# Respacing of the key projection, squaring and norm steps in the attention loop, earlier input loads, and residual and output DMAs moved to the ScalarE queue with an eight-slot residual ring

A Trainium2 kernel in raw Bass for eight cores, reviewed for correctness before it was run.

## The reference

~~~python
import numpy as np
import jax
import jax.numpy as jnp
def _softmax(x, axis=-1):
    return jax.nn.softmax(x, axis=axis)
def _gelu(x):
    return jax.nn.gelu(x, approximate=True)
def _silu(x):
    return jax.nn.silu(x)
def _sigmoid(x):
    return jax.nn.sigmoid(x)
def _layernorm(x, axis=-1, eps=1e-5):
    m = jnp.mean(x, axis=axis, keepdims=True)
    v = jnp.var(x, axis=axis, keepdims=True)
    return (x - m) / jnp.sqrt(v + eps)
def _scatter_add(tgt, idx, src, axis=0):
    return tgt.at[idx].add(src)
def _segment_sum(src, seg, n):
    return jax.ops.segment_sum(src, seg, n)
kernel_name = 'mk_seq_preln_d1_jaxref_2048_43f538'
def setup_inputs(seed: int = 0):
    np.random.seed(seed)
    _w = jnp.asarray
    def _L0_attn_setup():
        import jax, jax.numpy as jnp
        import numpy as np
        B, S, DIM = (2, 2048, 2048)
        H = 16
        NOPE, ROPE, VD = (128, 64, 128)
        QKD = NOPE + ROPE
        Q_LORA, KV_LORA = (768, 512)
        EPS = 1e-06
        THETA = 10000.0
        def rmsnorm(x, g):
            var = jnp.mean(x * x, axis=-1, keepdims=True)
            return x * jax.lax.rsqrt(var + EPS) * g
        def rope_cos_sin(seq_len, d, dtype=jnp.float32):
            inv_freq = 1.0 / THETA ** (jnp.arange(0, d, 2, dtype=jnp.float32) / d)
            t = jnp.arange(seq_len, dtype=jnp.float32)
            freqs = jnp.outer(t, inv_freq)
            return (jnp.cos(freqs).astype(dtype), jnp.sin(freqs).astype(dtype))
        def apply_rope(x, cos, sin):
            d2 = x.shape[-1] // 2
            x1, x2 = (x[..., :d2], x[..., d2:])
            c = cos[None, :, None, :]
            s = sin[None, :, None, :]
            return jnp.concatenate([x1 * c - x2 * s, x1 * s + x2 * c], axis=-1)
        key = jax.random.key(seed)
        ks = jax.random.split(key, 10)
        def w(k, fan_in, fan_out):
            return jax.random.normal(k, (fan_in, fan_out), jnp.float32) / np.sqrt(fan_in)
        return {'x': jax.random.normal(ks[0], (B, S, DIM), jnp.float32), 'w_dq': w(ks[1], DIM, Q_LORA), 'g_q': jnp.ones((Q_LORA,), jnp.float32), 'w_uq': w(ks[2], Q_LORA, H * QKD), 'w_dkv': w(ks[3], DIM, KV_LORA), 'w_kr': w(ks[4], DIM, ROPE), 'g_kv': jnp.ones((KV_LORA,), jnp.float32), 'w_uk': w(ks[5], KV_LORA, H * NOPE), 'w_uv': w(ks[6], KV_LORA, H * VD), 'w_o': w(ks[7], H * VD, DIM)}
    _L0_attn_in = _L0_attn_setup()
    def _L0_ffn_setup():
        import jax, jax.numpy as jnp
        import numpy as np
        DIM = 2048
        HID = 5632
        ZERO_POINT = 128.0
        def _qlinear(x, wq, scale):
            W = (wq.astype(jnp.float32) - ZERO_POINT) * scale[:, None]
            return jnp.einsum('bsd,hd->bsh', x, W)
        key = jax.random.key(seed)
        ks = jax.random.split(key, 7)
        B, S = (4, 2048)
        sg = jax.random.uniform(ks[1], (HID,)) * (0.02 / np.sqrt(DIM)) + 0.0001
        su = jax.random.uniform(ks[3], (HID,)) * (0.02 / np.sqrt(DIM)) + 0.0001
        sd = jax.random.uniform(ks[5], (DIM,)) * (0.02 / np.sqrt(HID)) + 0.0001
        return {'x': jax.random.normal(ks[0], (B, S, DIM), dtype=jnp.float32), 'wq_gate': jax.random.randint(ks[2], (HID, DIM), 0, 256, dtype=jnp.int32), 's_gate': sg, 'wq_up': jax.random.randint(ks[4], (HID, DIM), 0, 256, dtype=jnp.int32), 's_up': su, 'wq_down': jax.random.randint(ks[6], (DIM, HID), 0, 256, dtype=jnp.int32), 's_down': sd}
    _L0_ffn_in = _L0_ffn_setup()
    _d = {
        "L0_attn_x": _L0_attn_in["x"],
        "L0_attn_w_dq": _L0_attn_in["w_dq"],
        "L0_attn_g_q": _L0_attn_in["g_q"],
        "L0_attn_w_uq": _L0_attn_in["w_uq"],
        "L0_attn_w_dkv": _L0_attn_in["w_dkv"],
        "L0_attn_w_kr": _L0_attn_in["w_kr"],
        "L0_attn_g_kv": _L0_attn_in["g_kv"],
        "L0_attn_w_uk": _L0_attn_in["w_uk"],
        "L0_attn_w_uv": _L0_attn_in["w_uv"],
        "L0_attn_w_o": _L0_attn_in["w_o"],
        "L0_ffn_wq_gate": _L0_ffn_in["wq_gate"],
        "L0_ffn_s_gate": _L0_ffn_in["s_gate"],
        "L0_ffn_wq_up": _L0_ffn_in["wq_up"],
        "L0_ffn_s_up": _L0_ffn_in["s_up"],
        "L0_ffn_wq_down": _L0_ffn_in["wq_down"],
        "L0_ffn_s_down": _L0_ffn_in["s_down"],
    }
    _x0 = _d["L0_attn_x"]
    _d["L0_attn_x"] = jax.random.normal(jax.random.fold_in(jax.random.key(seed), 1), (4, 2048, 2048), dtype=_x0.dtype)
    del _x0
    return _d
def reference(L0_attn_x, L0_attn_w_dq, L0_attn_g_q, L0_attn_w_uq, L0_attn_w_dkv, L0_attn_w_kr, L0_attn_g_kv, L0_attn_w_uk, L0_attn_w_uv, L0_attn_w_o, L0_ffn_wq_gate, L0_ffn_s_gate, L0_ffn_wq_up, L0_ffn_s_up, L0_ffn_wq_down, L0_ffn_s_down):
    def _L0_attn_ref(x, w_dq, g_q, w_uq, w_dkv, w_kr, g_kv, w_uk, w_uv, w_o):
        import jax, jax.numpy as jnp
        import numpy as np
        B, S, DIM = (2, 2048, 2048)
        H = 16
        NOPE, ROPE, VD = (128, 64, 128)
        QKD = NOPE + ROPE
        Q_LORA, KV_LORA = (768, 512)
        EPS = 1e-06
        THETA = 10000.0
        def rmsnorm(x, g):
            var = jnp.mean(x * x, axis=-1, keepdims=True)
            return x * jax.lax.rsqrt(var + EPS) * g
        def rope_cos_sin(seq_len, d, dtype=jnp.float32):
            inv_freq = 1.0 / THETA ** (jnp.arange(0, d, 2, dtype=jnp.float32) / d)
            t = jnp.arange(seq_len, dtype=jnp.float32)
            freqs = jnp.outer(t, inv_freq)
            return (jnp.cos(freqs).astype(dtype), jnp.sin(freqs).astype(dtype))
        def apply_rope(x, cos, sin):
            d2 = x.shape[-1] // 2
            x1, x2 = (x[..., :d2], x[..., d2:])
            c = cos[None, :, None, :]
            s = sin[None, :, None, :]
            return jnp.concatenate([x1 * c - x2 * s, x1 * s + x2 * c], axis=-1)
        b, s, _ = x.shape
        scale = QKD ** (-0.5)
        q = rmsnorm(x @ w_dq, g_q) @ w_uq
        q = q.reshape(b, s, H, QKD)
        q_nope, q_pe = (q[..., :NOPE], q[..., NOPE:])
        kv = rmsnorm(x @ w_dkv, g_kv)
        k_nope = (kv @ w_uk).reshape(b, s, H, NOPE)
        v = (kv @ w_uv).reshape(b, s, H, VD)
        k_pe = (x @ w_kr)[:, :, None, :]
        cos, sin = rope_cos_sin(s, ROPE, x.dtype)
        q_pe = apply_rope(q_pe, cos, sin)
        k_pe = apply_rope(k_pe, cos, sin)
        scores = (jnp.einsum('bqhd,bkhd->bhqk', q_nope, k_nope) + jnp.einsum('bqhd,bkd->bhqk', q_pe, k_pe[:, :, 0, :])) * scale
        causal = jnp.tril(jnp.ones((s, s), bool))
        scores = jnp.where(causal[None, None], scores, jnp.finfo(scores.dtype).min)
        attn = jax.nn.softmax(scores, axis=-1)
        out = jnp.einsum('bhqk,bkhd->bqhd', attn, v).reshape(b, s, H * VD)
        return out @ w_o
    def _L0_ffn_ref(x, wq_gate, s_gate, wq_up, s_up, wq_down, s_down):
        import jax, jax.numpy as jnp
        import numpy as np
        DIM = 2048
        HID = 5632
        ZERO_POINT = 128.0
        def _qlinear(x, wq, scale):
            W = (wq.astype(jnp.float32) - ZERO_POINT) * scale[:, None]
            return jnp.einsum('bsd,hd->bsh', x, W)
        gate = _qlinear(x, wq_gate, s_gate)
        gate = jax.nn.silu(gate)
        up = _qlinear(x, wq_up, s_up)
        return _qlinear(gate * up, wq_down, s_down)
    x = L0_attn_x
    x = x + _L0_attn_ref(_layernorm(x, axis=-1), L0_attn_w_dq, L0_attn_g_q, L0_attn_w_uq, L0_attn_w_dkv, L0_attn_w_kr, L0_attn_g_kv, L0_attn_w_uk, L0_attn_w_uv, L0_attn_w_o)
    x = x + _L0_ffn_ref(_layernorm(x, axis=-1), L0_ffn_wq_gate, L0_ffn_s_gate, L0_ffn_wq_up, L0_ffn_s_up, L0_ffn_wq_down, L0_ffn_s_down)
    return x
~~~

## The kernel before

This version passed the check below.

Parts that the change does not touch are left out, as marked.

~~~python
import math
import numpy as np
import ml_dtypes
import concourse.bass as bass
import concourse.mybir as mybir
from concourse.bass_utils import run_bass_kernel_spmd
F32 = mybir.dt.float32
BF16 = mybir.dt.bfloat16
I32 = mybir.dt.int32
AF = mybir.ActivationFunctionType
ALU = mybir.AluOpType
AX = mybir.AxisListType
S = 2048
DM = 2048
H = 16
NOPE = 128
RD = 64
VD = 128
QL = 768
KVL = 512
HID = 5632
NQ = 1024
NT = 16
SCALE = float(1.0 / math.sqrt(192.0))
LN_EPS = 1e-5
RMS_EPS = 1e-6
MAGIC = 8388608.0
NH = HID // 128
TOP = 229344
BASE = TOP - 201 * 1024
STG = 3
RING = 6
AHEAD = 4
UNITS = 18
NU = H * UNITS
KRING = 3
LOOK = 2
VP = VD + 2
ROOT_BITS = float(0x1FBD1DF5)
C_HI = 6.28125
C_MID = float(np.float32(2 * np.pi - C_HI))
C_LO = float(np.float64(2 * np.pi) - np.float64(C_HI) - np.float64(np.float32(C_MID)))
INV2PI = float(1.0 / (2 * np.pi))
LOG1E4_32 = float(np.log(10000.0) / 32.0)
class Count:
    def __init__(self, nc, name, table):
        self.guard = nc.semaphore(name)
        self.h = self.guard.__enter__()
        self.name, self.table, self.n = name, table, 0
    def up(self, *key, by=1):
        self.n += by
        self.table[(self.name,) + key] = self.n
        return self.h, by
    def dma(self, *key):
        return self.up(*key, by=16)
    def also(self, *key):
# ... lines 57 to 61 left out
class Alloc:
# ... lines 63 to 73 left out
    def sb(self, name, shape, dt, side=None):
        return self.put(name, self.nc.sbuf_tensor("%s__%d" % (name, self.k), shape, dt, side=side))
    def ps(self, name, shape, dt=F32):
        return self.put(name, self.nc.psum_tensor("%s__%d" % (name, self.k), shape, dt))
# ... lines 78 to 83 left out
def dram(nc):
    d = Mem()
    def inp(name, shape, dt=F32):
        return nc.dram_tensor(name, shape, dt, kind="ExternalInput").ap()
# ... lines 88 to 106 left out
    d.y_out = nc.dram_tensor("y", [NQ, DM], F32, kind="ExternalOutput").ap()
    d.x1_scr = nc.dram_tensor("x1_scr", [NQ, DM], F32, kind="Internal").ap()
    return d
def memory(nc):
# ... lines 111 to 160 left out
    m.qr = [at("qr%d" % i, [128, H, 2, 32], BF16, 160 + 2 * i) for i in range(2)]
    m.qrs = [at("qrs%d" % i, [128, H, RD], BF16, 164 + 2 * i) for i in range(2)]
    m.qsq = [at("qsq%d" % i, [128, 512], BF16, 96 + 2 * i) for i in range(2)]
    m.q = at("q", [128, H, NQ], BF16, 136)
    m.qpe = at("qpe", [65, H, NQ], BF16, 168)
    m.kno = [at("kno%d" % i, [128, S], BF16, (108, 112, 132)[i]) for i in range(KRING)]
    m.p = [at("p%d" % i, [128, 512], BF16, 84 + i) for i in range(4)]
    m.po = [at("po%d" % i, [128, 768], BF16, 93 + 1.5 * i) for i in range(2)]
    m.cn = [at("cn%d" % i, [128, 2, 128], BF16, 92 + 0.5 * i) for i in range(2)]
    m.ksq = at("ksq", [128, S], BF16, 120)
    m.kpe_sq = at("kpe_sq", [64, S], BF16, 196)
    m.wuk = [at("wuk%d" % i, [128, 4, 512], BF16, 100 + 4 * i) for i in range(2)]
    m.qn = [at("qn%d" % i, [16, NQ], F32, (116, 88)[i]) for i in range(2)]
    m.wo_last = at("wo_last", [128, DM], BF16, 192)
    m.x1t = [at("x1t%d" % i, [128, DM], F32, 64 + 8 * i) for i in range(2)]
    m.x1r = [at("x1r%d" % i, [128, 512], F32, 64 + 2 * i) for i in range(4)]
    m.y1 = [at("y1%d" % i, [128, 512], F32, 72 + 2 * i) for i in range(4)]
    m.h2 = [at("h2%d" % i, [128, DM], BF16, (80, 196)[i]) for i in range(2)]
    m.gate = [at("gate%d" % i, [128, NQ], BF16, 80 + 2 * i) for i in range(2)]
    m.h2T = at("h2T", [128, 16, NQ], BF16, 84)
    m.ring = [at("ring%d" % i, [128, 2048], BF16, 116 + 4 * i if i < 5 else 192) for i in range(RING)]
    m.act = [at("act%d" % i, [128, NQ], BF16, 2 * i if i < 32 else 136 + 2 * (i - 32)) for i in range(NH)]
    m.sdbc = at("sdbc", [128, DM], F32, 160)
    m.stg = [at("stg%d" % i, [128, 2048], I32, 168 + 8 * i) for i in range(STG)]
    m.ps_h = ps("ps_h", [128, 16, 128], BF16)
    m.ps_kv = ps("ps_kv", [128, 512])
    m.ps_v = [ps("ps_v%d" % i, [128, 512]) for i in range(2)]
    m.ps_cq = ps("ps_cq", [128, 1024])
    m.ps_t = ps("ps_t", [128, 8, 128], BF16)
    al.free("ps_t", "ps_cq", "ps_v1", "ps_v0", "ps_kv", "ps_h")
    m.ps_nq = ps("ps_nq", [128, 1024])
    m.ps_q = [ps("ps_q%d" % i, [128, 512]) for i in range(2)]
# ... lines 193 to 197 left out
    al.free("ps_k1", "ps_k0", "ps_q3", "ps_q2", "ps_q1", "ps_q0", "ps_nq")
    m.ps_x = [None, [ps("ps_x1%d" % i, [128, 512]) for i in range(2)]]
    m.ps_s = [ps("ps_s%d" % i, [128, 512]) for i in range(3)]
    m.ps_x[0] = [ps("ps_x0%d" % i, [128, 512]) for i in range(2)]
# ... lines 202 to 213 left out
class Signals:
    def __init__(self, nc, table):
# ... lines 216 to 218 left out
            return self.every[-1]
        self.pe, self.dve, self.act, self.pool = c("pe_done"), c("dve_done"), c("act_done"), c("pool_done")
        self.pos_in, self.gkv_in, self.small = c("pos_in"), c("gkv_in"), c("small_in")
        self.x_in = [c("x_in%d" % i) for i in range(6)]
        self.xr_in = [c("xr_in%d" % i) for i in range(2)]
        self.wkvr_in = [c("wkvr_in%d" % i) for i in range(4)]
        self.wcq_in = [c("wcq_in%d" % i) for i in range(4)]
        self.wuv_in = c("wuv_in")
        self.wq_in = [c("wq_in%d" % i) for i in range(3)]
        self.wuk_in = [c("wuk_in%d" % i) for i in range(2)]
        self.bound_in = c("bound_in")
        self.wo_in = [c("wo_in%d" % i) for i in range(16)]
        self.x1_out = [c("x1_out0"), c("x1_out1")]
        self.stg_in = [c("stg_in%d" % i) for i in range(STG)]
        self.s_down_in = c("s_down_in")
        self.x1_in = [c("x1_in%d" % i) for i in range(4)]
        self.y_out = [c("y_out%d" % i) for i in range(4)]
    def leave(self):
        for c in reversed(self.every):
            c.guard.__exit__(None, None, None)
def x_slot(n):
    return n % 4 if n < 8 else 4 + n % 2
def kv_bank(m, n):
    return m.ps_v[0] if n < 8 and n % 2 else m.ps_kv
def turned_count(s, n):
    return s.act if n < 8 else s.dve
def head_of(u):
    return u // UNITS
PARTS = ((0,), (1, 7), (2, 6), (3, 5), (4,))
def slot_of(u):
    return 0 if u % UNITS < 5 else 1
def parts_of(u):
    r = u % UNITS
    if r < 5:
        return [(b, 64 * b) for b in PARTS[r]]
# ... lines 254 to 256 left out
def pass_of(u):
    return 2 * head_of(u) + slot_of(u)
def is_masked(u):
    return not 5 <= u % UNITS < 13
def is_odd(u):
    return is_masked(u) and len(parts_of(u)) == 2 and parts_of(u)[0][1] % 128 == 64
def score_columns(u):
    return [parts_of(u)[0][1], 0][:len(parts_of(u))]
def p_columns(u):
    return [320, 64] if is_odd(u) else score_columns(u)
def p_index(u):
    odd = sum(is_odd(r) for r in range(UNITS))
    n = sum(is_odd(r) == is_odd(u) for r in range(u % UNITS))
    return head_of(u) * odd + n if is_odd(u) else head_of(u) * (UNITS - odd) + n
def p_tile(m, u):
    return m.po[p_index(u) % 2] if is_odd(u) else m.p[p_index(u) % 4]
def p_before(u):
    ring = 2 if is_odd(u) else 4
    for w in range(u - 1, -1, -1):
        if is_odd(w) == is_odd(u) and p_index(w) == p_index(u) - ring:
            return w
    return None
def value_steps(u):
    steps = []
    for (kc, q0), p0 in zip(parts_of(u), p_columns(u)):
        for c in range(3, q0 // 128 - 1, -1):
            steps.append((is_masked(u) and c == q0 // 128, kc, c, p0 + 128 * c - q0))
    return sorted(steps, key=lambda x: x[0])
def key_step(u):
    h, r = head_of(u), u % UNITS
    return (h + LOOK, (r - 2) // 4) if h < H - LOOK and r in (2, 6, 10, 14) else None
def norm_step(u):
    return head_of(u) + LOOK if u % UNITS == 17 and head_of(u) < H - LOOK else None
def ctx_done(u):
    r = u % UNITS
    return 4 * head_of(u) + (3, 4, 16, 17).index(r) if r in (3, 4, 16, 17) else None
def ctx_turn(u):
    return ctx_done(u - 2) if u >= 2 else None
def ctx_bank(m, k):
    return m.ps_x[k // 2 % 2][k % 2]
def ctx_rows(m, k):
    return ctx_bank(m, k)[:, 0:2 * (VD + 1)].rearrange("p (c f) -> p c f", c=2)
def ctx_columns(m, k):
    return ctx_bank(m, k)[:, 260:388].bitcast(BF16)
def sync_program(e, d, m, s):
    def rows(n):
        src = d.x_oth if n < 8 else d.x_own
        e.dma_start(out=m.x[x_slot(n)][:, :], in_=src[(n % 8) * 128:(n % 8 + 1) * 128, :]).then_inc(*s.x_in[x_slot(n)].dma(n))
    rows(0)
    e.dma_start(out=m.pos[:, :], in_=d.pos).then_inc(*s.pos_in.dma("positions"))
    e.wait_ge(*s.x_in[0].at(0))
    rows(1)
    e.dma_start(out=m.gkv[:, :], in_=d.g_kv_b).then_inc(*s.gkv_in.dma("g kv"))
    for n in range(2, NT):
        if n < 4:
            e.wait_ge(*s.wkvr_in[2 * n - 3].at("kvr"))
        elif n < 8:
            e.wait_ge(*s.act.at("h", n - 4))
        elif n >= 10:
            e.wait_ge(*s.act.at("h", n - 2))
        rows(n)
        if n == 5:
            for out_t, in_t in ((m.second[:, :], d.second), (m.gq[:, :], d.g_q_b),
                                (m.sgate_c[:, :], d.s_gate_t), (m.sup_c[:, :], d.s_up_t)):
                e.dma_start(out=out_t, in_=in_t).then_inc(*s.small.dma("constants"))
    for h in range(H):
        e.wait_ge(*s.dve.at("bound", h))
        e.dma_start(out=m.qpe[64:65, h, :], in_=m.bnd[h:h + 1, :]).then_inc(*s.bound_in.dma(h))
    sync_second(e, d, m, s)
def gpsimd_program(e, d, m, s):
    pool = s.pool
    e.iota(m.invfr[:, :], [[1, 32]], base=0, channel_multiplier=0,
           allow_small_or_imprecise_dtypes=True).then_inc(*pool.up("iota freq"))
    e.iota(m.idif[:, :], [[-1, 128]], base=0, channel_multiplier=1,
           allow_small_or_imprecise_dtypes=True).then_inc(*pool.up("iota identity"))
    e.iota(m.mdif[:, :], [[1, 64]], base=0, channel_multiplier=-1,
           allow_small_or_imprecise_dtypes=True).then_inc(*pool.up("iota mask"))
    e.wait_ge(*s.x_in[0].at(0))
    for i in range(4):
        e.dma_start(out=m.wkvr[:, 4 * i:4 * i + 4, :], in_=d.w_kvr[:, 4 * i:4 * i + 4, :]).then_inc(*s.wkvr_in[i].dma("kvr"))
    e.wait_ge(*s.pe.at("kv", 0))
    for i in range(4):
        e.dma_start(out=m.wcq[:, 4 * i:4 * i + 4, :], in_=d.w_cq[:, 4 * i:4 * i + 4, :]).then_inc(*s.wcq_in[i].dma("cq"))
    e.wait_ge(*s.pe.at("kv", 5))
    e.dma_start(out=m.wuv[:, :, :], in_=d.w_uv).then_inc(*s.wuv_in.dma("uv"))
    e.wait_ge(*s.pe.at("projected", NT - 1))
    e.dma_start(out=m.wq[0][:, :, :], in_=d.w_uq_pe).then_inc(*s.wq_in[0].dma("pe"))
    e.dma_start(out=m.wq[1][:, :, :], in_=d.w_uq_no[0, :, :, :]).then_inc(*s.wq_in[1].dma("no", 0))
    e.wait_ge(*s.pe.at("v", 63))
    e.dma_start(out=m.wq[2][:, :, :], in_=d.w_uq_no[1, :, :, :]).then_inc(*s.wq_in[2].dma("no", 1))
    e.memset(m.v[:, :, :, VD:VP], 1.0).then_inc(*pool.up("ones column"))
    qa = m.qa[:, :, :].rearrange("p (h two) f -> p h two f", two=2)
    qb = m.qb[:, :, :].rearrange("p (h two) f -> p h two f", two=2)
    for t in range(8):
        b = t % 2
        e.wait_ge(*s.dve.at("q products", t))
# ... lines 353 to 358 left out
    for g in range(2):
        e.dma_start(out=m.wuk[g][:, :, :], in_=d.w_uk[g, :, :, :]).then_inc(*s.wuk_in[g].dma(g))
    e.wait_ge(*s.pe.at("q", 2 * H - 1))
    for po in m.po:
        e.memset(po[:, 0:64], 0.0).then_inc(*pool.up("zeros"))
        e.memset(po[:, 256:320], 0.0).then_inc(*pool.up("zeros"))
    for i in range(NU):
        if is_masked(i):
# ... lines 367 to 374 left out
            e.tensor_tensor(p, p, mask, ALU.mult).then_inc(*pool.up("masked", i))
        h = head_of(i)
        if i % UNITS == 8:
            if h:
                e.wait_ge(*s.pe.at("values", h * UNITS - 1))
                e.dma_start(out=m.wo_sb[:, h - 1, :], in_=d.w_o[(h - 1) * 128:h * 128, :]).then_inc(*s.wo_in[h - 1].dma("o"))
            if h == H - 1:
                e.wait_ge(*s.pe.at("scores", 14 * UNITS - 1))
                e.dma_start(out=m.wo_last[:, :], in_=d.w_o[h * 128:(h + 1) * 128, :]).then_inc(*s.wo_in[h].dma("o"))
            if h in (4 - LOOK, 8 - LOOK):
                g = 2 if h == 4 - LOOK else 3
                e.wait_ge(*s.pe.at("k", 4 * g - 5, 3))
                e.dma_start(out=m.wuk[g % 2][:, :, :], in_=d.w_uk[g, :, :, :]).then_inc(*s.wuk_in[g % 2].dma(g))
    gpsimd_second(e, d, m, s)
def tensor_program(t, d, m, s):
# ... lines 390 to 401 left out
    def project_kv(n, c0=0, c1=16):
        if c0 == 0:
            t.wait_ge(*s.dve.at("hT", n))
            t.wait_ge(*s.act.at("hT", n))
            if n >= 2:
                t.wait_ge(*s.dve.at("kv", n - 2 if n < 9 else n - 1))
        if n == 0:
            t.wait_ge(*s.wkvr_in[c0 // 4].at("kvr"))
        for c in range(c0, c1):
            i = t.matmul(kv_bank(m, n)[:, :], m.hT[n % 2][:, c, :], m.wkvr[:, c, 0:KVL], start=(c == 0), stop=(c == 15))
        if c1 == 16:
            i.then_inc(*pe.up("kv", n))
    def project_rest(n):
        hT = m.hT[n % 2]
# ... lines 416 to 428 left out
    def turn_kv(n):
        t.wait_ge(*s.dve.at("kv", n))
        t.wait_ge(*s.dve.at("k rotated", n))
        if n > 8:
# ... lines 433 to 435 left out
        for c in range(4):
            t.transpose(m.ps_t[:, c, :], m.kvn[n % 2][:, c * 128:(c + 1) * 128], m.iden[:, :])
        t.transpose(m.ps_t[0:64, 4, :], m.kvn[n % 2][:, KVL:KVL + RD], m.iden[:, :]).then_inc(*pe.up("kv turned", n))
    def turn_cq(n):
        t.wait_ge(*s.dve.at("cq", n))
# ... lines 441 to 502 left out
    def turn_queries(n):
# ... lines 504 to 506 left out
        else:
            t.wait_ge(*s.dve.at("k pe max", 1))
        rows = m.qr[n % 2][:, :, :, :].rearrange("p h two f -> p h (two f)")
        for h in range(H):
# ... lines 511 to 533 left out
    def query_norms(h):
        for n in range(2):
            t.wait_ge(*s.act.at("q squares", h, n))
            if h == 0:
                t.wait_ge(*s.dve.at("k pe max", 0))
            elif h == 8:
                t.wait_ge(*s.act.at("q length", 0))
# ... lines 541 to 561 left out
    def project_keys(h, n, out):
        g = h // 4
        if h % 4 == 0 and n == 0:
            t.wait_ge(*s.wuk_in[g % 2].at(g))
        for c in range(4):
# ... lines 567 to 575 left out
    def first_norms(j):
        if j == 4:
            t.wait_ge(*s.dve.at("k max", 0))
        key_norms(j // 4, j % 4, m.ps_k[1][:, :])
    for h in range(8, H):
# ... lines 581 to 600 left out
    for i in range(NU + 2):
        if i < NU:
            h, sl = head_of(i), slot_of(i)
            if i % UNITS == 0:
                t.wait_ge(*s.bound_in.at(h))
            if i >= 3:
                t.wait_ge(*s.act.at("exp", i - 3))
            elif i < 2:
                t.wait_ge(*(s.act if i else s.dve).at("q", 28 + i))
            else:
                t.wait_ge(*s.dve.at("q", 30))
            for (kc, q0), b0 in zip(parts_of(i), score_columns(i)):
                out = m.ps_s[i % 3][:, b0:b0 + 512 - q0]
                t.matmul(out, m.kno[h % KRING][:, kc * 128:(kc + 1) * 128],
                         m.q[:, h, sl * 512 + q0:(sl + 1) * 512], start=True, stop=False)
                i2 = t.matmul(out, m.kpe[:, kc * 128:(kc + 1) * 128],
                              m.qpe[:, h, sl * 512 + q0:(sl + 1) * 512], start=False, stop=True)
            i2.then_inc(*pe.up("scores", i))
        if i < 2:
            continue
        u = i - 2
        h, p = head_of(u), pass_of(u)
        if key_step(u) is not None:
            hk, n = key_step(u)
            if n:
                t.wait_ge(*s.act.at("k", hk, n - 1))
            else:
                t.wait_ge(*s.dve.at("k max", hk - 1))
            project_keys(hk, n, m.ps_f[:, :])
        if norm_step(u) is not None:
            t.wait_ge(*s.act.at("k", norm_step(u), 3))
            for n in range(4):
                key_norms(norm_step(u), n, m.ps_f[:, :])
        if ctx_turn(u) is not None:
            turn_context(ctx_turn(u))
        first, done = u % UNITS in (0, 5), ctx_done(u)
        steps = value_steps(u)
        t.wait_ge(*s.act.at("exp", u))
        for j, (masked, kc, c, p0) in enumerate(steps):
            if masked:
                t.wait_ge(*s.pool.at("masked", u))
            k = 2 * p + c // 2
            if first and c % 2 and p >= 2:
                t.wait_ge(*s.dve.at("ctx", k - 4))
            last = done == k and all(x[2] // 2 != c // 2 for x in steps[j + 1:])
            i2 = t.matmul(ctx_rows(m, k)[:, c % 2, :], p_tile(m, u)[:, p0:p0 + 128], m.v[:, h, kc, 0:VD + 1],
                          start=(first and c % 2 == 1), stop=last)
        i2.then_inc(*pe.up("values", u))
    tensor_second(t, d, m, s)
def vector_program(v, d, m, s):
# ... lines 651 to 660 left out
    v.wait_ge(*s.pool.at("iota mask"))
    v.tensor_scalar(m.iden[:, :], m.idif[:, :], 0.0, None, ALU.is_equal).then_inc(*dve.up("identity"))
    def angles():
        v.wait_ge(*s.act.at("freq"))
# ... lines 665 to 667 left out
        after()
        v.tensor_scalar(m.tk[:, :, :], m.ta[:, :, :], INV2PI, None, ALU.mult).then_inc(*dve.up("turns"))
        after()
        v.tensor_scalar(m.tk[:, :, :], m.tk[:, :, :], MAGIC, None, ALU.add).then_inc(*dve.up("turns up"))
        after()
        v.tensor_scalar(m.tk[:, :, :], m.tk[:, :, :], -MAGIC, None, ALU.add).then_inc(*dve.up("turns whole"))
        for part in (C_HI, C_MID, C_LO):
            after()
# ... lines 676 to 688 left out
    def moments(n):
        st = m.st[n % 3]
        v.wait_ge(*s.x_in[x_slot(n)].at(n))
        if n >= 3:
            v.wait_ge(*s.act.at("h", n - 3))
        for j in range(4):
            v.bn_stats(st[:, 6 * j:6 * j + 6], m.x[x_slot(n)][:, j * 512:(j + 1) * 512]).then_inc(*dve.up("stats", n, j))
        after()
        v.bn_aggr(st[:, 24:26], st[:, 0:24]).then_inc(*dve.up("var", n))
# ... lines 698 to 708 left out
    def kv_rows(n):
        rs = m.rs[n % 2]
        v.wait_ge(*s.act.at("kv dev", n))
        v.reciprocal(rs[:, 4:5], rs[:, 2:3]).then_inc(*dve.up("kv rdev", n))
        after()
        if n >= 2:
            v.wait_ge(*s.pe.at("kv turned", n - 2))
        v.scalar_tensor_tensor(m.kvn[n % 2][:, 0:KVL], kv_bank(m, n)[:, :], rs[:, 4:5], m.gkv[:, :],
                               ALU.mult, ALU.mult).then_inc(*dve.up("kv", n))
    def rotate_key(n):
        v.wait_ge(*(s.act.at("cq dev", n) if n >= 8 else s.pe.at("projected", n)))
# ... lines 720 to 751 left out
    moments(3)
    v.wait_ge(*s.gkv_in.at("g kv"))
    v.tensor_scalar(m.mask[0:64, :], m.mdif[0:64, :], 0.0, None, ALU.is_ge).then_inc(*dve.up("mask own"))
    kv_rows(0)
    rotate_key(0)
# ... lines 757 to 809 left out
    def rotated_key_max():
        for i in range(2):
            ps = m.ps_qt[0:16, :, :].rearrange("p h f -> p (h f)").bitcast(F32) if i else m.ps_nq[0:16, :]
            v.wait_ge(*s.pe.at("k pe norms", 2 * i + 1))
            v.reduce_max(m.kmx[:, 20 + i:21 + i], ps, AX.X).then_inc(*dve.up("k pe max", i))
        after()
        v.reduce_max(m.kmx[:, 22:23], m.kmx[:, 20:22], AX.X).then_inc(*dve.up("k pe max of all"))
    for n in range(8):
        v.wait_ge(*s.pe.at("q pe", n))
# ... lines 819 to 829 left out
    query_sums(7)
    def key_squares(h, n):
        sl = slice(n * 512, (n + 1) * 512)
        v.wait_ge(*s.act.at("k", h, n))
# ... lines 834 to 836 left out
    def key_max(h, ps):
        v.wait_ge(*s.pe.at("k norms", h))
        v.reduce_max(m.kmr[:, :], ps, AX.X).then_inc(*dve.up("k max", h))
        after()
        for n in range(4):
            v.tensor_copy(m.kmx[:, n:n + 1], m.kmr[32 * n:32 * n + 16, :]).then_inc(*dve.up("k max of piece", h, n))
    def bound(h):
        k2, z, r, w = m.kmx[:, 16:17], m.kmx[:, 17:18], m.kmx[:, 18:19], m.kmx[:, 19:20]
        after()
        v.reduce_max(k2, m.kmx[:, 0:4], AX.X).then_inc(*dve.up("k max of", h))
        after()
        v.tensor_add(k2, k2, m.kmx[:, 22:23]).then_inc(*dve.up("k max of both", h))
        after()
        v.tensor_scalar(z.bitcast(I32), k2.bitcast(I32), 0.5, ROOT_BITS, ALU.mult, ALU.add).then_inc(*dve.up("root guess", h))
# ... lines 851 to 860 left out
    for h in range(8, H):
        j = h - 8
        query_rows(h)
        if j == 4:
            key_max(0, m.ps_k[1][:, :])
            bound(0)
        key_squares(j // 4, j % 4)
    key_max(1, m.ps_k[1][:, :])
    bound(1)
    def normalise(k):
        v.reciprocal(m.rec[k % 2][:, :], ctx_rows(m, k)[:, :, VD]).then_inc(*dve.up("one over sum", k))
        after()
        if k >= 2:
            v.wait_ge(*s.pe.at("ctx turned", k - 2))
        v.tensor_tensor(m.cn[k % 2][:, :, :], ctx_rows(m, k)[:, :, 0:VD],
                        m.rec[k % 2][:, :].unsqueeze(2).to_broadcast([128, 2, VD]), ALU.mult).then_inc(*dve.up("ctx rows", k))
    for u in range(NU):
        if u and key_step(u - 1) is not None:
            key_squares(*key_step(u - 1))
        if ctx_turn(u) is not None:
            context_columns(v, m, s, ctx_turn(u))
        if ctx_done(u) is not None:
            v.wait_ge(*s.pe.at("values", u))
            normalise(ctx_done(u))
        if norm_step(u) is not None:
            key_max(norm_step(u), m.ps_f[:, :])
            bound(norm_step(u))
    vector_second(v, d, m, s)
def context_columns(v, m, s, k):
    v.wait_ge(*s.pe.at("ctx turned", k))
    q0 = k % 4 * 256
    v.tensor_copy(m.q[:, k // 4, q0:q0 + 256], ctx_columns(m, k)).then_inc(*s.dve.up("ctx", k))
def kv_columns(copy, e, m, s, count, n):
    off, c0 = (64, n * 256) if n < 8 else (0, (n - 8) * 256)
    e.wait_ge(*s.pe.at("kv turned", n))
    copy(m.kvT[:, :, c0:c0 + 256].rearrange("p c (b k) -> p c b k", b=2)[:, :, :, off:off + 64],
         m.ps_t[:, 0:4, :].rearrange("p c (b k) -> p c b k", b=2)).then_inc(*count.up("kvT rows", n))
    copy(m.kpe[0:64, c0:c0 + 256].rearrange("p (b k) -> p b k", b=2)[:, :, off:off + 64],
         m.ps_t[0:64, 4, :].rearrange("p (b k) -> p b k", b=2)).then_inc(*count.up("kvT", n))
def scalar_program(a, d, m, s):
# ... lines 901 to 909 left out
    def normalise(n):
        st = m.st[n % 3]
        a.wait_ge(*s.dve.at("shift", n))
        if n >= 2:
            a.wait_ge(*s.pe.at("turned", n - 2, 1))
        a.activation(m.h[n % 2][:, :], m.x[x_slot(n)][:, :], AF.Identity, bias=st[:, 28:29], scale=st[:, 27:28]).then_inc(*act.up("h", n))
    def turned_right(n):
        a.wait_ge(*s.pe.at("turned", n, 1))
# ... lines 918 to 922 left out
    def kv_root(n):
        rs = m.rs[n % 2]
        a.wait_ge(*s.pe.at("kv", n))
        if n >= 2:
            a.wait_ge(*s.pe.at("kv turned", n - 2))
        a.activation(m.kvn[n % 2][:, 0:KVL], kv_bank(m, n)[:, :], AF.Square, accum_out=rs[:, 0:1]).then_inc(*act.up("kv squares", n))
        after()
        a.activation(rs[:, 2:3], rs[:, 0:1], AF.Sqrt, scale=1.0 / KVL, bias=m.epsrms[:, 0:1]).then_inc(*act.up("kv dev", n))
    def cq_root(n):
        rs = m.rs[n % 2]
# ... lines 933 to 1035 left out
    for i in range(NU + 2):
        if i < NU:
            p, bank = p_tile(m, i), m.ps_s[i % 3]
            a.wait_ge(*s.pe.at("scores", i))
            if p_before(i) is not None:
                a.wait_ge(*s.pe.at("values", p_before(i)))
            if is_odd(i):
# ... lines 1043 to 1045 left out
            else:
                b0 = 256 if len(parts_of(i)) == 1 and parts_of(i)[0][1] else 0
                a.activation(p[:, b0:512], bank[:, b0:512], AF.Exp, scale=SCALE).then_inc(*act.up("exp", i))
        if i >= 2 and key_step(i - 2) is not None:
            key_rows(*key_step(i - 2), m.ps_f[:, :])
    scalar_second(a, d, m, s)
def ring_free(s, i):
    return s.pe.at("used", i - RING)
def sync_second(e, d, m, s):
    def weights(i):
        if i == 0:
            e.wait_ge(*s.pe.at("scores", 12 * UNITS - 1))
        if i >= STG:
            e.wait_ge(*s.dve.at("cast", i - STG))
        if i < 2 * NH:
            src = (d.wg if i % 2 == 0 else d.wu)[i // 2, :, :]
        else:
            src = d.wd[(i - 2 * NH) // 11, (i - 2 * NH) % 11, :, :]
        e.dma_start(out=m.stg[i % STG][:, :], in_=src).then_inc(*s.stg_in[i % STG].dma(i))
    for tt in range(8):
        b = tt % 2
        if tt >= 2:
            e.wait_ge(*s.act.at("ln2 h", tt - 2))
            e.wait_ge(*s.x1_out[b].at(tt - 2))
        else:
            e.wait_ge(*s.pe.at("k", H - 1, 3))
        e.dma_start(out=m.x1t[b][:, :], in_=d.x_own[tt * 128:(tt + 1) * 128, :]).then_inc(*s.xr_in[b].dma("ln2", tt))
        if tt < AHEAD:
            weights(tt)
    for i in range(AHEAD, 2 * NH + 44):
        weights(i)
def gpsimd_second(e, d, m, s):
    for tt in range(8):
        e.wait_ge(*s.dve.at("x1", tt, 3))
        e.dma_start(out=d.x1_scr[tt * 128:(tt + 1) * 128, :], in_=m.x1t[tt % 2][:, :]).then_inc(*s.x1_out[tt % 2].dma(tt))
    e.wait_ge(*s.pe.at("o", 7, 3))
    e.dma_start(out=m.sdbc[:, :], in_=d.s_down_b).then_inc(*s.s_down_in.dma("s_down"))
    e.wait_ge(*s.x1_out[0].at(6))
    e.wait_ge(*s.x1_out[1].at(7))
    e.wait_ge(*s.act.at("ln2 h", 7))
    for ds in range(4):
        for tt in range(8):
            i = ds * 8 + tt
            b = i % 4
            if i >= 4:
                e.wait_ge(*s.dve.at("y", i - 4))
                e.dma_start(out=d.y_out[((i - 4) % 8) * 128:((i - 4) % 8 + 1) * 128, (i - 4) // 8 * 512:((i - 4) // 8 + 1) * 512],
                            in_=m.y1[b][:, :]).then_inc(*s.y_out[b].dma(i - 4))
            e.dma_start(out=m.x1r[b][:, :],
                        in_=d.x1_scr[tt * 128:(tt + 1) * 128, ds * 512:(ds + 1) * 512]).then_inc(*s.x1_in[b].dma(i))
    for i in range(28, 32):
        b = i % 4
        e.wait_ge(*s.dve.at("y", i))
        e.dma_start(out=d.y_out[(i % 8) * 128:(i % 8 + 1) * 128, 1536:2048], in_=m.y1[b][:, :]).then_inc(*s.y_out[b].dma(i))
    for i in range(28, 32):
        e.wait_ge(*s.y_out[i % 4].at(i))
def o_bank(tt, ds):
    return (tt * 4 + ds + 2) % 6
def tensor_second(t, d, m, s):
    pe = s.pe
    def turn(tt):
        t.wait_ge(*s.act.at("ln2 h", tt))
        if tt:
            t.wait_ge(*s.dve.at("h2T", tt - 1))
            t.wait_ge(*s.act.at("h2T", tt - 1))
        for c in range(16):
            i = t.transpose(m.ps_t2[:, c, :], m.h2[tt % 2][:, c * 128:(c + 1) * 128], m.iden[:, :])
            if c in (7, 15):
                i.then_inc(*pe.up("h2 turned", tt, c // 8))
    def turn_context(k):
        t.wait_ge(*s.dve.at("ctx rows", k))
# ... lines 1117 to 1120 left out
    for tt in range(8):
        for ds in range(4):
            n = tt * 4 + ds
            if n >= 6:
                t.wait_ge(*s.dve.at("x1", (n - 6) // 4, (n - 6) % 4))
            elif n >= 4:
                t.wait_ge(*s.dve.at("ctx", 4 * H - 6 + n))
            for c in range(16):
                if n == 0:
                    t.wait_ge(*s.wo_in[c].at("o"))
                i = t.matmul(m.ps_o[o_bank(tt, ds)][:, :], m.q[:, c:c + 1, tt * 128:(tt + 1) * 128],
                             m.wo_sb[:, c:c + 1, ds * 512:(ds + 1) * 512] if c < H - 1 else m.wo_last[:, ds * 512:(ds + 1) * 512],
                             start=(c == 0), stop=(c == 15))
            i.then_inc(*pe.up("o", tt, ds))
            if n == 0:
                turn_context(4 * H - 2)
# ... lines 1137 to 1166 left out
    for ds in range(4):
# ... lines 1168 to 1177 left out
        for tt in range(8):
            if ds:
                t.wait_ge(*s.dve.at("y", (ds - 1) * 8 + tt))
            elif tt == 0:
                t.wait_ge(*s.dve.at("act", NH - 2))
# ... lines 1183 to 1197 left out
        for tt in range(8):
            part(9, 11, tt).then_inc(*pe.up("y", ds * 8 + tt))
        pe.also("used", g0 + 9)
        pe.also("used", g0 + 10)
def vector_second(v, d, m, s):
    dve = s.dve
    def cast(i):
        v.wait_ge(*s.stg_in[i % STG].at(i))
        if i >= RING:
            v.wait_ge(*ring_free(s, i))
        v.tensor_scalar(m.ring[i % RING][:, :], m.stg[i % STG][:, :], -128.0, None, ALU.add).then_inc(*dve.up("cast", i))
    for tt in range(8):
        b = tt % 2
        st = m.st2[b]
        for ds in range(4):
            v.wait_ge(*s.pe.at("o", tt, ds))
            if ds == 0:
                v.wait_ge(*s.xr_in[b].at("ln2", tt))
            xp = m.x1t[b][:, ds * 512:(ds + 1) * 512]
            v.tensor_add(xp, m.ps_o[o_bank(tt, ds)][:, :], xp).then_inc(*dve.up("x1", tt, ds))
            v.wait_ge(*dve.now())
            v.bn_stats(st[:, ds * 6:(ds + 1) * 6], xp).then_inc(*dve.up("x1 stats", tt, ds))
            if tt == 0 and ds == 0:
                context_columns(v, m, s, 4 * H - 2)
                context_columns(v, m, s, 4 * H - 1)
        v.wait_ge(*dve.now())
        v.bn_aggr(st[:, 24:26], st[:, 0:24]).then_inc(*dve.up("ln2 var", tt))
        if tt:
            h2t_left(v, m, s, tt - 1)
        if tt < AHEAD:
            cast(tt)
        v.wait_ge(*s.act.at("ln2 dev", tt))
        v.reciprocal(st[:, 27:28], st[:, 26:27]).then_inc(*dve.up("ln2 rdev", tt))
        v.wait_ge(*dve.now())
        v.tensor_scalar(st[:, 28:29], st[:, 24:25], st[:, 27:28], -1.0, ALU.mult, ALU.mult).then_inc(*dve.up("ln2 shift", tt))
    h2t_left(v, m, s, 7)
    for hc in range(NH):
# ... lines 1235 to 1238 left out
        v.scalar_tensor_tensor(m.act[hc][:, :], m.ps_up[hc % 2][:, :], m.sup_c[:, hc:hc + 1], m.gate[hc % 2][:, :],
                               ALU.mult, ALU.mult).then_inc(*dve.up("act", hc))
    v.wait_ge(*s.s_down_in.at("s_down"))
    for ds in range(4):
        for sec in range(11):
            i = 2 * NH + ds * 11 + sec + AHEAD
            if i < 2 * NH + 44:
                cast(i)
        for tt in range(8):
            i = ds * 8 + tt
            b = i % 4
            v.wait_ge(*s.pe.at("y", i))
            if i >= 4:
                v.wait_ge(*s.y_out[b].at(i - 4))
            v.tensor_mul(m.y1[b][:, :], m.ps_y[tt][:, :], m.sdbc[:, ds * 512:(ds + 1) * 512]).then_inc(*dve.up("scaled", i))
            v.wait_ge(*s.x1_in[b].at(i))
            v.wait_ge(*dve.now())
            v.tensor_add(m.y1[b][:, :], m.y1[b][:, :], m.x1r[b][:, :]).then_inc(*dve.up("y", i))
def h2t_left(v, m, s, tt):
    v.wait_ge(*s.pe.at("h2 turned", tt, 0))
    v.tensor_copy(m.h2T[:, 0:8, tt * 128:(tt + 1) * 128], m.ps_t2[:, 0:8, :]).then_inc(*s.dve.up("h2T", tt))
def scalar_second(a, d, m, s):
    act = s.act
    def h2t_right(tt):
        a.wait_ge(*s.pe.at("h2 turned", tt, 1))
        a.activation(m.h2T[:, 8:16, tt * 128:(tt + 1) * 128], m.ps_t2[:, 8:16, :], AF.Copy).then_inc(*act.up("h2T", tt))
    for tt in range(8):
        b = tt % 2
        st = m.st2[b]
        a.wait_ge(*s.dve.at("ln2 var", tt))
        a.activation(st[:, 26:27], st[:, 25:26], AF.Sqrt, bias=m.epsln[:, 0:1]).then_inc(*act.up("ln2 dev", tt))
        a.wait_ge(*s.dve.at("ln2 shift", tt))
        if tt >= 2:
            a.wait_ge(*s.pe.at("h2 turned", tt - 2, 1))
        a.activation(m.h2[b][:, :], m.x1t[b][:, :], AF.Identity, bias=st[:, 28:29],
                     scale=st[:, 27:28]).then_inc(*act.up("ln2 h", tt))
        if tt:
            h2t_right(tt - 1)
    h2t_right(7)
    for hc in range(NH):
        a.wait_ge(*s.pe.at("gate up", hc, 0))
        if hc >= 2:
            a.wait_ge(*s.dve.at("act", hc - 2))
        a.activation(m.gate[hc % 2][:, :], m.ps_gate[hc % 2][:, :], AF.Silu,
                     scale=m.sgate_c[:, hc:hc + 1]).then_inc(*act.up("silu", hc))
def lay_out(table):
    nc = bass.Bass("TRN2", target_bir_lowering=False)
    d, m, s = dram(nc), memory(nc), Signals(nc, table)
    with nc.Block() as block:
        block.sync(lambda e: sync_program(e, d, m, s))
        block.tensor(lambda e: tensor_program(e, d, m, s))
        block.vector(lambda e: vector_program(e, d, m, s))
        block.scalar(lambda e: scalar_program(e, d, m, s))
        block.gpsimd(lambda e: gpsimd_program(e, d, m, s))
    s.leave()
    return nc
def build_nc():
    table = {}
    lay_out(table)
    return lay_out(table)
def up_tiles(w):
# ... lines 1300 to 1305 left out
def kernel(**inputs):
# ... lines 1307 to 1328 left out
    }
    if "nc" not in _cache:
        _cache["nc"] = build_nc()
    nc = _cache["nc"]
# ... lines 1333 to 1352 left out
~~~

## The change

The change spreads the work for the key two heads ahead more evenly over the 18 units of a head. Key projections move to units 2, 7, 11 and 14, VectorE squares them at units 8, 9, 13 and 15, and the norms and bound follow at unit 5 of the next head. Two early waits that pace the input loads are loosened. In the last phase the residual loads and output stores move from the GpSimd queue to the ScalarE queue, with eight residual slots prefetched instead of four and `y1` placed over the finished `h2T`.

~~~diff
--- before.py
+++ after.py
@@ -172,10 +172,10 @@
     m.wuk = [at("wuk%d" % i, [128, 4, 512], BF16, 100 + 4 * i) for i in range(2)]
     m.qn = [at("qn%d" % i, [16, NQ], F32, (116, 88)[i]) for i in range(2)]
     m.wo_last = at("wo_last", [128, DM], BF16, 192)
     m.x1t = [at("x1t%d" % i, [128, DM], F32, 64 + 8 * i) for i in range(2)]
-    m.x1r = [at("x1r%d" % i, [128, 512], F32, 64 + 2 * i) for i in range(4)]
-    m.y1 = [at("y1%d" % i, [128, 512], F32, 72 + 2 * i) for i in range(4)]
+    m.x1r = [at("x1r%d" % i, [128, 512], F32, 64 + 2 * i) for i in range(8)]
+    m.y1 = [at("y1%d" % i, [128, 512], F32, 84 + 2 * i) for i in range(4)]
     m.h2 = [at("h2%d" % i, [128, DM], BF16, (80, 196)[i]) for i in range(2)]
     m.gate = [at("gate%d" % i, [128, NQ], BF16, 80 + 2 * i) for i in range(2)]
     m.h2T = at("h2T", [128, 16, NQ], BF16, 84)
     m.ring = [at("ring%d" % i, [128, 2048], BF16, 116 + 4 * i if i < 5 else 192) for i in range(RING)]
@@ -230,9 +230,9 @@
         self.wo_in = [c("wo_in%d" % i) for i in range(16)]
         self.x1_out = [c("x1_out0"), c("x1_out1")]
         self.stg_in = [c("stg_in%d" % i) for i in range(STG)]
         self.s_down_in = c("s_down_in")
-        self.x1_in = [c("x1_in%d" % i) for i in range(4)]
+        self.x1_in = [c("x1_in%d" % i) for i in range(8)]
         self.y_out = [c("y_out%d" % i) for i in range(4)]
     def leave(self):
         for c in reversed(self.every):
             c.guard.__exit__(None, None, None)
@@ -283,11 +283,14 @@
             steps.append((is_masked(u) and c == q0 // 128, kc, c, p0 + 128 * c - q0))
     return sorted(steps, key=lambda x: x[0])
 def key_step(u):
     h, r = head_of(u), u % UNITS
-    return (h + LOOK, (r - 2) // 4) if h < H - LOOK and r in (2, 6, 10, 14) else None
+    return (h + LOOK, (2, 7, 11, 14).index(r)) if h < H - LOOK and r in (2, 7, 11, 14) else None
+def square_step(u):
+    h, r = head_of(u), u % UNITS
+    return (h + LOOK, (8, 9, 13, 15).index(r)) if h < H - LOOK and r in (8, 9, 13, 15) else None
 def norm_step(u):
-    return head_of(u) + LOOK if u % UNITS == 17 and head_of(u) < H - LOOK else None
+    return head_of(u) - 1 + LOOK if u % UNITS == 5 and 1 <= head_of(u) <= H - LOOK else None
 def ctx_done(u):
     r = u % UNITS
     return 4 * head_of(u) + (3, 4, 16, 17).index(r) if r in (3, 4, 16, 17) else None
 def ctx_turn(u):
@@ -308,9 +311,9 @@
     rows(1)
     e.dma_start(out=m.gkv[:, :], in_=d.g_kv_b).then_inc(*s.gkv_in.dma("g kv"))
     for n in range(2, NT):
         if n < 4:
-            e.wait_ge(*s.wkvr_in[2 * n - 3].at("kvr"))
+            e.wait_ge(*s.wkvr_in[2 * n - 4].at("kvr"))
         elif n < 8:
             e.wait_ge(*s.act.at("h", n - 4))
         elif n >= 10:
             e.wait_ge(*s.act.at("h", n - 2))
@@ -333,9 +336,9 @@
            allow_small_or_imprecise_dtypes=True).then_inc(*pool.up("iota mask"))
     e.wait_ge(*s.x_in[0].at(0))
     for i in range(4):
         e.dma_start(out=m.wkvr[:, 4 * i:4 * i + 4, :], in_=d.w_kvr[:, 4 * i:4 * i + 4, :]).then_inc(*s.wkvr_in[i].dma("kvr"))
-    e.wait_ge(*s.pe.at("kv", 0))
+    e.wait_ge(*s.x_in[x_slot(5)].at(5))
     for i in range(4):
         e.dma_start(out=m.wcq[:, 4 * i:4 * i + 4, :], in_=d.w_cq[:, 4 * i:4 * i + 4, :]).then_inc(*s.wcq_in[i].dma("cq"))
     e.wait_ge(*s.pe.at("kv", 5))
     e.dma_start(out=m.wuv[:, :, :], in_=d.w_uv).then_inc(*s.wuv_in.dma("uv"))
@@ -621,15 +624,17 @@
         u = i - 2
         h, p = head_of(u), pass_of(u)
         if key_step(u) is not None:
             hk, n = key_step(u)
-            if n:
+            if n == 1 and h or n == 0 and h == 0:
+                t.wait_ge(*s.dve.at("k max", hk - 1))
+            elif n:
                 t.wait_ge(*s.act.at("k", hk, n - 1))
             else:
-                t.wait_ge(*s.dve.at("k max", hk - 1))
+                t.wait_ge(*s.act.at("k", hk - 1, 3))
             project_keys(hk, n, m.ps_f[:, :])
         if norm_step(u) is not None:
-            t.wait_ge(*s.act.at("k", norm_step(u), 3))
+            t.wait_ge(*(s.act.at("k", h + LOOK, 0) if h < H - LOOK else s.act.at("k", norm_step(u), 3)))
             for n in range(4):
                 key_norms(norm_step(u), n, m.ps_f[:, :])
         if ctx_turn(u) is not None:
             turn_context(ctx_turn(u))
@@ -874,10 +879,10 @@
             v.wait_ge(*s.pe.at("ctx turned", k - 2))
         v.tensor_tensor(m.cn[k % 2][:, :, :], ctx_rows(m, k)[:, :, 0:VD],
                         m.rec[k % 2][:, :].unsqueeze(2).to_broadcast([128, 2, VD]), ALU.mult).then_inc(*dve.up("ctx rows", k))
     for u in range(NU):
-        if u and key_step(u - 1) is not None:
-            key_squares(*key_step(u - 1))
+        if square_step(u) is not None:
+            key_squares(*square_step(u))
         if ctx_turn(u) is not None:
             context_columns(v, m, s, ctx_turn(u))
         if ctx_done(u) is not None:
             v.wait_ge(*s.pe.at("values", u))
@@ -1079,27 +1084,8 @@
         e.wait_ge(*s.dve.at("x1", tt, 3))
         e.dma_start(out=d.x1_scr[tt * 128:(tt + 1) * 128, :], in_=m.x1t[tt % 2][:, :]).then_inc(*s.x1_out[tt % 2].dma(tt))
     e.wait_ge(*s.pe.at("o", 7, 3))
     e.dma_start(out=m.sdbc[:, :], in_=d.s_down_b).then_inc(*s.s_down_in.dma("s_down"))
-    e.wait_ge(*s.x1_out[0].at(6))
-    e.wait_ge(*s.x1_out[1].at(7))
-    e.wait_ge(*s.act.at("ln2 h", 7))
-    for ds in range(4):
-        for tt in range(8):
-            i = ds * 8 + tt
-            b = i % 4
-            if i >= 4:
-                e.wait_ge(*s.dve.at("y", i - 4))
-                e.dma_start(out=d.y_out[((i - 4) % 8) * 128:((i - 4) % 8 + 1) * 128, (i - 4) // 8 * 512:((i - 4) // 8 + 1) * 512],
-                            in_=m.y1[b][:, :]).then_inc(*s.y_out[b].dma(i - 4))
-            e.dma_start(out=m.x1r[b][:, :],
-                        in_=d.x1_scr[tt * 128:(tt + 1) * 128, ds * 512:(ds + 1) * 512]).then_inc(*s.x1_in[b].dma(i))
-    for i in range(28, 32):
-        b = i % 4
-        e.wait_ge(*s.dve.at("y", i))
-        e.dma_start(out=d.y_out[(i % 8) * 128:(i % 8 + 1) * 128, 1536:2048], in_=m.y1[b][:, :]).then_inc(*s.y_out[b].dma(i))
-    for i in range(28, 32):
-        e.wait_ge(*s.y_out[i % 4].at(i))
 def o_bank(tt, ds):
     return (tt * 4 + ds + 2) % 6
 def tensor_second(t, d, m, s):
     pe = s.pe
@@ -1250,11 +1236,11 @@
             v.wait_ge(*s.pe.at("y", i))
             if i >= 4:
                 v.wait_ge(*s.y_out[b].at(i - 4))
             v.tensor_mul(m.y1[b][:, :], m.ps_y[tt][:, :], m.sdbc[:, ds * 512:(ds + 1) * 512]).then_inc(*dve.up("scaled", i))
-            v.wait_ge(*s.x1_in[b].at(i))
+            v.wait_ge(*s.x1_in[i % 8].at(i))
             v.wait_ge(*dve.now())
-            v.tensor_add(m.y1[b][:, :], m.y1[b][:, :], m.x1r[b][:, :]).then_inc(*dve.up("y", i))
+            v.tensor_add(m.y1[b][:, :], m.y1[b][:, :], m.x1r[i % 8][:, :]).then_inc(*dve.up("y", i))
 def h2t_left(v, m, s, tt):
     v.wait_ge(*s.pe.at("h2 turned", tt, 0))
     v.tensor_copy(m.h2T[:, 0:8, tt * 128:(tt + 1) * 128], m.ps_t2[:, 0:8, :]).then_inc(*s.dve.up("h2T", tt))
 def scalar_second(a, d, m, s):
@@ -1280,8 +1266,24 @@
         if hc >= 2:
             a.wait_ge(*s.dve.at("act", hc - 2))
         a.activation(m.gate[hc % 2][:, :], m.ps_gate[hc % 2][:, :], AF.Silu,
                      scale=m.sgate_c[:, hc:hc + 1]).then_inc(*act.up("silu", hc))
+    a.wait_ge(*s.x1_out[0].at(6))
+    a.wait_ge(*s.x1_out[1].at(7))
+    a.wait_ge(*s.act.at("ln2 h", 7))
+    def residual(i):
+        a.dma_start(out=m.x1r[i % 8][:, :], in_=d.x1_scr[i % 8 * 128:(i % 8 + 1) * 128,
+                                                         i // 8 * 512:(i // 8 + 1) * 512]).then_inc(*s.x1_in[i % 8].dma(i))
+    for i in range(8):
+        residual(i)
+    for i in range(32):
+        a.wait_ge(*s.dve.at("y", i))
+        a.dma_start(out=d.y_out[i % 8 * 128:(i % 8 + 1) * 128, i // 8 * 512:(i // 8 + 1) * 512],
+                    in_=m.y1[i % 4][:, :]).then_inc(*s.y_out[i % 4].dma(i))
+        if i + 8 < 32:
+            residual(i + 8)
+    for i in range(28, 32):
+        a.wait_ge(*s.y_out[i % 4].at(i))
 def lay_out(table):
     nc = bass.Bass("TRN2", target_bir_lowering=False)
     d, m, s = dram(nc), memory(nc), Signals(nc, table)
     with nc.Block() as block:
~~~

## The check

The check is the build for the chip, then a run in the instruction-level simulator with its race detector on. The run must end, and the outputs must be finite and agree with the reference within bounds. The ways it can end:

A. it passes
B. a data race: two accesses to the same memory (SBUF, PSUM or DRAM) that nothing orders, a PSUM bank conflict among them
C. a semaphore race: a wait that different increments can meet, or an increment or clear that is not ordered with a wait and can change what the wait sees
D. deadlock or hang: instructions wait on each other for ever, whether the build finds the cycle, the simulator stops, or the run times out
E. NaN or inf turns up in an output or on the way
F. wrong values: finite, but they differ from the reference by more than the check allows
G. a read of memory that was never written or still holds another tile's data, or an access out of bounds
H. the build refuses the kernel: no space, an operand or instruction that the hardware rules do not allow, or a check of the builder such as low-precision accumulation
I. the chip stops the program with an error

## The review, before the run

**`ps_f`, one bank shared by projections and norms.** For head h≥1 the PE order is: key h+2 piece 0 (unit 2), norms of key h+1 (unit 5), pieces 1, 2 and 3 (units 7, 11, 14).
- Piece 0 waits `s.act.at("k", hk - 1, 3)`, the last reader of the bank.
- The norms wait `s.act.at("k", h + LOOK, 0)`, so ScalarE has copied piece 0 out.
- Piece 1 waits `s.dve.at("k max", hk - 1)`. Here hk-1 = h+1, exactly the key normed at unit 5.
- Pieces 2 and 3 wait for the previous piece's copy.
- In head 0, piece 0 keeps the old wait on `k max` 1, and piece 1 falls through to the `elif`.
- Head 14 projects no key, so its norms wait `act k(15, 3)`.

`norm_step` covers heads 1..14, so keys 2..15 are each normed once.

**`ksq`, single buffer.** Key h+2 is squared from unit 8 of head h. PE reads key h+1's squares at unit 5. VectorE itself passes `key_max(h+1)`, which waits `pe.at("k norms", h + 1)`, before unit 8. Safe.

**`kno`, ring of 3.** Key h+2 replaces key h-1. The last scores of head h-1 precede the projection in PE order, and ScalarE copies only after the projection. The squares of key h-1 are ordered through the PE norms. Safe.

**Bound.** `bound(hk)` now runs at unit 5 of head hk-1, and scores of head hk need `bound_in.at(h)` 13 units later. Key 15 is done at head 14.

**Deadlock.**
- Squares at 8, 9, 13 and 15 each follow their projections at 2, 7, 11 and 14.
- PE at unit 7 needs VectorE at unit 5. That needs PE values of unit 4, the norms and the context turn of unit 5, all earlier.
- ScalarE copies at i = u+2, after `exp(i)`, whose scores PE issues first in the same step.

No cycle found.

**`wuk` reload.** Group 2 is loaded in head 2 after `pe k(3,3)` and needed at head 6. Group 3 is loaded in head 6 and needed at head 10. Safe.

**`x1r`.** Eight slots of 2 KiB cover 64..80, exactly the old `x1t` range. ScalarE waits `x1_out[0].at(6)`, `x1_out[1].at(7)` and `ln2 h` 7. These cover the reads of `x1t` and the writes to `x1_scr`. `act` 0 to 31 end at 64 and `gate` starts at 80. Slot i%8 is refilled only after `dve.at("y", i)`, its last reader.

**`y1` at 84..92** lies over `h2T`. The first write waits `pe.at("y", 0)`, which follows every gate and up matmul in PE order. Reuse waits `y_out[b].at(i - 4)`.

**Semaphores.** `x1_in[i % 8]` takes dma(i+8) only after `y` i, and VectorE passed the wait for i before that. `y_out[i % 4]` has the same shape. `x_in[1]` reaches 32 at n=5 and is never raised again. The count rises to about 64 of the 256 on the core, of which some are reserved.

**Output slices.** `i % 8 * 128` and `i // 8 * 512` reproduce the old rows and columns. The last four stores are awaited. DMA from the ScalarE queue is allowed.

**Early loads.** Tiles 2 and 3 use x slots for the first time, so their `wkvr_in` waits look like pacing only.

**Numerics.** No arithmetic changed. `reduce_max` runs over all of `ps_f`, rows outside the norm rows included. Those are finite, and only rows 32n..32n+15 are used.

**Least trusted place.** The `wcq` load now waits `x_in[x_slot(5)].at(5)` instead of `pe kv 0`, and the address of `wcq` is not shown. If it overlaid the angle scratch, the old wait might have ordered it. The new wait orders only up to `act h` 1. Tile 5 lands about when `wkvr` does, so the old wait also reads as DMA pacing. There is no deadlock here, since `h` 1 does not need `wcq`.

A 0.86, B 0.06, C 0.01, D 0.03, E 0.005, F 0.015, G 0.01, H 0.005, I 0.005.

Forecast: A

## The result

The version passed the check. It also gave the right result on a Trainium2 chip.

## Which parts matter

Each of these was run through the same check:

- the change without its part at lines 625 to 631 (from `if n:`) of the kernel before: deadlocked ("DeadlockException: Deadlock detected! / simulate(): machine quiescent with 5 timeline(s) still parked — deadlock: /   core 0 I-12222: parked on SemWait { wait: SyncWait { sync_type: semaphore, id: 100, ant_name: Some("pe_done"), wait_mode: sem_ge_imm, wait_value: Some(301), wait_reg: None }, receive_overhead_ns: 11 }")
- the change without its part at lines 878 to 1101 (from `if u and key_step(u - 1) is not None:`) of the kernel before: failed with a data race ("RaceCondition: Single-core race (core 0) / WRITE(x1r0_108) without proper synchronization with prior op WRITE(x1r0_108) that updates x1_in0 to 16, but this WRITE only waited on x1_in0 >= 0. Both are SDMA packets (numbered per (queue, engine) ring, over the whole run, in the order their producers registered them): prior is packets on SWDGE queue 0 (qPoolDynamic) engines 0,1,2,3,4,5,6,7,8,9,10,11,12,13,14,15 (#41 on engine 0); current is packets on HWDGE queue of Activation (qActDynamicHW) engines 0,1,2,3,4,5,6,7,8,9,10,11,12,13,14,15 (#0 on engine 0): dif")
- the change without its part at lines 1254 to 1284 (from `v.wait_ge(*s.x1_in[b].at(i))`) of the kernel before: deadlocked ("DeadlockException: Deadlock detected! / simulate(): machine quiescent with 5 timeline(s) still parked — deadlock: /   core 0 I-10329: parked on SemWait { wait: SyncWait { sync_type: semaphore, id: 101, ant_name: Some("dve_done"), wait_mode: sem_ge_imm, wait_value: Some(1046), wait_reg: None }, receive_overhead_ns: 12 }")

## Why

**`ps_f` and the order on PE.** The bank now takes, in each head h from 1 to 13, piece 0 of key h+2 (unit 2), the norms of key h+1 (unit 5), then pieces 1, 2 and 3 (units 7, 11, 14). Each use waits for the reader of the one before:
- Piece 0 waits `s.act.at("k", hk - 1, 3)`, the copy of the previous key's last piece.
- The norms wait `s.act.at("k", h + LOOK, 0)`, the copy of piece 0.
- Piece 1 waits `s.dve.at("k max", hk - 1)`, VectorE's read of the norms.
- Pieces 2 and 3 wait `s.act.at("k", hk, n - 1)`.

Head 0 has no norm step, so its piece 0 keeps `k max` 1. Head 14 projects no key, so its norms wait for piece 3 of key 15.

The run with the old waits decides that these lines are needed. There the first piece of a key waits on `k max` of the key before. In head 1 the waiter is PE at unit 2, wanting `k max` 2. VectorE raises it in `key_max(2)` at unit 5, after `s.pe.at("k norms", h)`, and PE issues those norms at its own unit 5, later in its program. PE would wait for itself. The run deadlocked, which agrees with this count; the printed line shows only one of the five parked timelines.

**`ksq`.** Squares of key h+2 start at unit 8. VectorE has by then passed `key_max` of key h+1 at unit 5, so PE has finished reading the old squares. The old placement would put them from unit 3 in VectorE's program, ahead of `key_max` at unit 5. That slip alone is not run: the run that restored it also restored the GpSimd residual loop, and its message names `x1r0`, not `ksq`. Lines 834 to 836, inside `key_squares`, are left out, so a second guard there is possible.

**`x1r` and its semaphores.** The old loop has to go when the new one comes. With GpSimd's loop kept beside ScalarE's, both wrote `x1r0`: the tool names SWDGE queue 0 as prior and the Activation HWDGE queue as current. With ScalarE's loop removed instead, and VectorE's `x1_in[b]` and `x1r[b]` lines put back, no engine raises `x1_in` or `y_out`, and the run deadlocked.

In the full change `for i in range(8): residual(i)` fills eight slots of 2 KiB, 64 to 80, the old `x1t` range. The waits on `x1_out[0]`, `x1_out[1]` and `ln2 h` 7 cover the reads of `x1t` and the writes of `x1_scr`. Slot i % 8 is refilled only after `a.wait_ge(*s.dve.at("y", i))`, so each `x1_in` semaphore has at most one DMA in flight.

**`y1` at 84 to 92.** It lies over `h2T`, whose last readers are the gate and up matmuls. The first write waits `pe.at("y", 0)`, later in PE order. Reuse waits `y_out[b].at(i - 4)`. Left at 72, `y1` would have overlapped slots 4 to 7 of the larger ring (not run).

**What stays open.** No leave-out run covers the loosened `wkvr_in` waits, the `wcq` wait on tile 5, the `y1` address or the new unit numbers. The address of `wcq` is not shown. The pass says that the detector saw no race there, not which line orders the accesses.

## On a chip

The simulator's run has one set of timings, and DMA arrival order could differ on silicon, where by the Trainium skill's PSUM page a bank collision ends in an error status and often wrong data. For this version a Trainium2 run is reported with the right result, which agrees with the ordering in the code, though how many runs were made is not shown.

## The review in hindsight

The forecast of A was right. The deciding step was the walk over `ps_f`, use by use, with the key numbers put in: piece 1 waits `s.dve.at("k max", hk - 1)` and "Here hk-1 = h+1, exactly the key normed at unit 5". Together with piece 0 waiting on `s.act.at("k", hk - 1, 3)`, that covers the place where the old waits deadlock, as the run without the new ones shows. Treating heads 0 and 14 separately mattered too, since both take a different branch of the new waits.

The `x1r` paragraph gave the address range and the reuse wait. It did not say in words that GpSimd's loop had to go at the same time; the run with both loops shows this to be a live hazard.

One place was left on a guess. "Tile 5 lands about when `wkvr` does" rests on no printed line, and the address of `wcq` is in lines left out. The review named this as the least trusted place and put 0.06 on a race, which was fair.

## What to carry to other kernels

When steps that share one buffer change order on an engine, list the new order and follow each wait back through the other engines to check that it does not depend on a later step of the waiting engine; an old wait left in place can make an engine wait for its own later instruction. When a DMA loop moves to another queue, check that the old loop is gone and that the new one raises every semaphore still waited on: keeping both raced here, and keeping neither deadlocked. Work the first and last trips separately, since their neighbours are missing.
